# Four text transformer layers, joint image-text attention and a gated expert network

A Trainium2 kernel in raw Bass, and a series of changes to it. Each change is traced through the code, then its result is given.

Each engine runs its own instruction stream, and counting semaphores alone order the streams. Text attention runs in a loop over four layers; joint attention then takes two units per batch, image rows and text rows, through the same `attend_pe`, `attend_act` and `attend_dve` pipeline. In it PE forms masked scores in PSUM banks 0 to 3, DVE takes the row maximum, ACT takes the exponential into `probs`, PE transposes that into banks 4 and 5 and multiplies by the values in bank 6, and DVE divides by the denominator column. During joint attention ACT and Pool also split the expert weights into `w_hi` and `w_lo`, while Pool spreads the keys by head. The expert loop then runs three trips of two chunks, each chunk over 16 routed experts and one shared one, and adds the transposed result to `x_tok`.

## The inputs

The reference program's inputs, by name, type and shape:

~~~text
x: float32 [16, 1, 128, 128]
x_txt: int32 [16, 77]
mask_BS_f1_0: float32 [16, 77]
L0_tok_W1_w: float32 [128, 256]
L0_tok_W1_b: float32 [128]
L0_tok_W1_sw: float32 [128, 256]
L0_tok_W1_sb: float32 [128]
L0_tok_W2_w: float32 [128, 256]
L0_tok_W2_b: float32 [128]
L0_tok_W2_sw: float32 [128, 256]
L0_tok_W2_sb: float32 [128]
L0_tok_W3_w: float32 [128, 128]
L0_tok_W3_b: float32 [128]
L0_tok_eps_in1: float32 [256]
L0_tok_eps_out1: float32 [128]
L0_tok_eps_in2: float32 [256]
L0_tok_eps_out2: float32 [128]
L0_txt_item_emb: float32 [100001, 128]
L0_txt_pos_emb: float32 [200, 128]
L0_txt_Wq: float32 [4, 128, 128]
L0_txt_bq: float32 [4, 128]
L0_txt_Wk: float32 [4, 128, 128]
L0_txt_bk: float32 [4, 128]
L0_txt_Wv: float32 [4, 128, 128]
L0_txt_bv: float32 [4, 128]
L0_txt_Wo: float32 [4, 128, 128]
L0_txt_bo: float32 [4, 128]
L0_txt_ln1_g: float32 [4, 128]
L0_txt_ln1_b: float32 [4, 128]
L0_txt_ln2_g: float32 [4, 128]
L0_txt_ln2_b: float32 [4, 128]
L0_txt_W1: float32 [4, 128, 512]
L0_txt_b1: float32 [4, 512]
L0_txt_W2: float32 [4, 512, 128]
L0_txt_b2: float32 [4, 128]
L0_txt_lnf_g: float32 [128]
L0_txt_lnf_b: float32 [128]
L0_attn_w_qkv: float32 [384, 128]
L0_attn_b_qkv: float32 [384]
L0_attn_w_u: float32 [128, 128]
L0_attn_b_u: float32 [128]
L0_attn_w_out: float32 [128, 128]
L0_attn_b_out: float32 [128]
L0_ffn_gate_w: float32 [16, 128]
L0_ffn_expert_bias: float32 [16]
L0_ffn_shared_gate_up: float32 [256, 128]
L0_ffn_shared_down: float32 [128, 128]
L0_ffn_expert_gate_up: float32 [16, 256, 128]
L0_ffn_expert_down: float32 [16, 128, 128]
~~~

## The kernel

This version passes the check below. Parts that the changes do not touch are left out, as marked.

~~~python
from contextlib import ExitStack
import numpy as np
import concourse.bass as bass
from concourse import mybir
F32 = mybir.dt.float32
F32R = mybir.dt.float32r
BF16 = mybir.dt.bfloat16
I32 = mybir.dt.int32
U32 = mybir.dt.uint32
ALU = mybir.AluOpType
ACT = mybir.ActivationFunctionType
AX = mybir.AxisListType
P = 128
D = 128
B = 16
NH, HD = 8, 16
VW = HD + 1
LAYERS = 4
S_IMG, S_TXT = 64, 77
S_ALL = S_IMG + S_TXT
K_JOINT = S_ALL // 2 + 1
IMG_TILES = B * S_IMG // P
TXT_TOKENS = B * S_TXT
TXT_TILES = -(-TXT_TOKENS // P)
TILES = IMG_TILES + TXT_TILES
LAST_ROWS = TXT_TOKENS - (TXT_TILES - 1) * P
COLS = TILES * P
T0 = IMG_TILES * P
FF = 4
E = 16
CHUNK_TILES = 3
CHUNK = CHUNK_TILES * P
CHUNKS = TILES // CHUNK_TILES
EW = 3 * D
STAGE = 4
EPS = 1e-5
FAR = -1e30
Q_SCALE = 1.0 / np.sqrt(HD)
EXP_CAP = 30.0
def groups_of(first, count):
    return [(t, min(4, first + count - t)) for t in range(first, first + count, 4)]
TXT_GROUPS = groups_of(IMG_TILES, TXT_TILES)
ALL_GROUPS = groups_of(0, TILES)
NG = len(TXT_GROUPS)
NA = len(ALL_GROUPS)
C_ID, C_CAUSAL, C_JOINT, C_MASKL, C_HEAD, C_POS = 0, 128, 205, 276, 353, 361
C_IOTA = 489
C_ALL = 505
PAD_ROW = 96
V_G1, V_B1, V_BQ, V_BK, V_G2, V_B2, V_BF = 0, 1, 2, 3, 4, 5, 6
V_ALL = 10
R_BV, R_BO, R_B2 = 0, 128, 256
JV_BQ, JV_BK, JV_BU = 0, 1, 2
JR_BV, JR_BO, JR_W3B, JR_FG, JR_FB, JR_EB = 0, 128, 256, 384, 512, 640
JR_ALL = 656
class Unit:
    def __init__(self, nq, nk, qcol, kslot, vals, mask_l, mask_r, c_off, kexp_no):
        self.nq, self.nk, self.qcol, self.kslot, self.vals = nq, nk, qcol, kslot, vals
        self.mask_l, self.mask_r, self.c_off, self.kexp_no = mask_l, mask_r, c_off, kexp_no
class Passed:
    def __init__(self, l):
        self.l = l
    def __call__(self, k):
        return self.l * B + k
    def group(self, g):
        return self.l * (B // 4) + g
class Norms:
    def __init__(self, groups, norms):
        self.groups, self.norms = groups, norms
    def __call__(self, k):
        return self.groups + k
    def norm(self):
        return self.norms + 1
def build(nc, a, out):
    ctx = ExitStack()
    with ctx:
        def sb(name, shape, dt=F32):
            return ctx.enter_context(nc.sbuf_tensor(name, shape, dt))
        def sem(name):
            return ctx.enter_context(nc.semaphore(name))
# ... lines 81 to 99 left out
        mv = sb("mv", [P, TILES, 2])
        wait_carrier = sb("wait_carrier", [1, 1])
        veps = sb("veps", [P, TILES])
        rstd = sb("rstd", [P, TILES])
        k_exp = sb("k_exp", [P, 2, NH * S_TXT])
        v_joint = sb("v_joint", [P, B, NH, VW])
        probs = sb("probs", [P, 2, 2, 4 * S_TXT])
        probsT = sb("probsT", [P, 2, 2, 4 * S_TXT])
        pad_in = probsT[:].rearrange("p a b k -> p (a b k)")
        neg_max = sb("neg_max", [P, 2, NH], BF16)
        r_den = sb("r_den", [P, NH])
        ctx_sb_t = sb("ctx_sb_t", [P, 2, D])
        jw = sb("jw", [P, 5 * D])
        jvec = sb("jvec", [P, 3])
        jrow = sb("jrow", [P, JR_ALL])
        idx = sb("idx", [P, TXT_TILES], I32)
        w_gate = sb("w_gate", [P, E])
        select = sb("select", [P, E, P], F32R)
        gateT = sb("gateT", [P, COLS], F32R)
# ... lines 119 to 124 left out
        def after_keys(k):
            n = TILES * E
            return kT[:, k * n:(k + 1) * n].rearrange("p (t e) -> p t e", t=TILES)
        aff, route, route2, route3 = (after_keys(k) for k in range(4))
        with ExitStack() as early:
            def sbe(name, shape, dt=F32):
                return early.enter_context(nc.sbuf_tensor(name, shape, dt))
# ... lines 132 to 158 left out
        ps = ctx.enter_context(nc.psum_tensor("ps", [P, 8, 512], F32))
# ... lines 160 to 193 left out
        xn_ready = sem("xn_ready")
        xT_psum = sem("xT_psum")
        hT_sb = sem("hT_sb")
        q_psum, k_psum, v_psum, u_psum = sem("q_psum"), sem("k_psum"), sem("v_psum"), sem("u_psum")
        q_sb, k_sb, v_sb, u_sb = sem("q_sb"), sem("k_sb"), sem("v_sb"), sem("u_sb")
        kexp_sb = sem("kexp_sb")
        bias_added = sem("bias_added")
        scores_psum = sem("scores_psum")
        max_sb = sem("max_sb")
        shifted_psum = sem("shifted_psum")
        probs_sb = sem("probs_sb")
        pTa_psum, pTb_psum = sem("pTa_psum"), sem("pTb_psum")
        pTa_sb, pTb_sb = sem("pTa_sb"), sem("pTb_sb")
        o_psum = sem("o_psum")
        rden_sb = sem("rden_sb")
        ctx_sb = sem("ctx_sb")
        c_psum = sem("c_psum")
        ctxT_sb = sem("ctxT_sb")
        wo_psum = sem("wo_psum")
# ... lines 213 to 231 left out
        s_out = sem("s_out")
        def kview(slot, nk):
            return k_exp[:, slot, 0:NH * nk].rearrange("p (h k) -> p h k", h=NH)
        def text_units():
            return [Unit(S_TXT, S_TXT, T0 + b * S_TXT, kview(b % 2, S_TXT), v_txt[:, b],
                         mask_l_bf[0:PAD_ROW + 1, :], txt_mask[0:PAD_ROW + 1, b, :],
                         (b % 4) * S_TXT, b) for b in range(B)]
        def joint_units():
            units = []
            for b in range(B):
                keys = kview(b % 2, K_JOINT)
                units.append(Unit(S_IMG, S_IMG, b * S_IMG, keys, v_joint[:, b], ident_bf[0:S_IMG, :],
                                  txt_mask[0:S_IMG, 0, 0:S_IMG], (b % 2) * S_IMG, b))
                units.append(Unit(S_TXT, K_JOINT, T0 + b * S_TXT, keys, v_joint[:, b], ident_bf[0:S_TXT, :],
                                  joint_mask[0:S_TXT, :], 2 * S_IMG + (b % 2) * S_TXT, b))
            return units
        def scores_at(i, u):
            s = 2 * (i % 2)
            return ps[0:u.nq, s:s + 2, 0:4 * u.nk]
        def attend_pe(pe, units, at, kexp_at):
            n = len(units)
            for i in range(n + 3):
                if i < n:
                    u = units[i]
                    pe.wait_ge(kexp_sb, kexp_at(u.kexp_no + 1))
                    if i >= 2:
                        pe.wait_ge(probs_sb, at(i - 1))
                    for half in range(2):
                        s = 2 * (i % 2) + half
                        dst = ps[0:u.nq, s, 0:4 * u.nk]
                        nc.tensor.matmul(dst, qT[:, u.qcol:u.qcol + u.nq],
                                         u.kslot[:, 4 * half:4 * half + 4, 0:u.nk],
                                         start=True, stop=False, skip_group_check=True)
                        last = nc.tensor.matmul(dst, u.mask_l[:, 0:u.nq],
                                                u.mask_r.unsqueeze(1).broadcast_to([u.mask_r.shape[0], 4, u.nk]),
                                                start=False, stop=False, skip_group_check=True)
                    last.then_inc(scores_psum, 1)
                if 0 <= i - 1 < n:
                    u, j = units[i - 1], i - 1
                    pe.wait_ge(probs_sb, at(j + 1))
                    if j >= 1:
                        pe.wait_ge(pTa_sb, at(j))
                    for h in range(NH):
                        if h == 4 and j >= 1:
                            pe.wait_ge(pTb_sb, at(j))
                        last = nc.tensor.transpose(
                            ps[0:u.nk, 4 + h // 4, (h % 4) * u.nq:(h % 4 + 1) * u.nq],
                            probs[0:u.nq, j % 2, h // 4, (h % 4) * u.nk:(h % 4 + 1) * u.nk],
                            ident[0:u.nq, 0:u.nq])
                        if h % 4 == 3:
                            last.then_inc((pTa_psum, pTb_psum)[h // 4], 1)
                if 0 <= i - 2 < n:
                    u, j = units[i - 2], i - 2
                    pe.wait_ge(pTa_sb, at(j + 1))
                    if j >= 1:
                        pe.wait_ge(ctx_sb, at(j))
                    for h in range(NH):
                        if h == 4:
                            pe.wait_ge(pTb_sb, at(j + 1))
                        last = nc.tensor.matmul(
                            ps[0:u.nq, 6, h * VW:(h + 1) * VW],
                            probsT[0:u.nk, j % 2, h // 4, (h % 4) * u.nq:(h % 4 + 1) * u.nq],
                            u.vals[0:u.nk, h, :], start=True, stop=True)
                    last.then_inc(o_psum, 1)
                if i < n:
                    u = units[i]
                    pe.wait_ge(max_sb, at(i + 1))
                    for half in range(2):
                        s = 2 * (i % 2) + half
                        last = nc.tensor.matmul(
                            ps[0:u.nq, s, 0:4 * u.nk], ident_bf[0:u.nq, 0:u.nq],
                            neg_max[0:u.nq, i % 2, 4 * half:4 * half + 4].unsqueeze(2)
                            .broadcast_to([u.nq, 4, u.nk]),
                            start=False, stop=True, skip_group_check=True)
                    last.then_inc(shifted_psum, 1)
                if 0 <= i - 3 < n:
                    u, j = units[i - 3], i - 3
                    pe.wait_ge(ctx_sb, at(j + 1))
                    if j % 4 == 0 and j >= 4:
                        pe.wait_ge(ctxT_sb, at.group(j // 4))
                    nc.tensor.transpose(ps[:, 7, u.c_off:u.c_off + u.nq], ctx_sb_t[0:u.nq, j % 2, :],
                                        ident[0:u.nq, 0:u.nq]).then_inc(c_psum, 1)
        def attend_act(act, units, at, evict_ctx, beside=lambda i: None):
            n = len(units)
            for i in range(n + 3):
                if 0 <= i - 1 < n:
                    u, j = units[i - 1], i - 1
                    act.wait_ge(pTb_psum, at(j + 1))
                    if j >= 2:
                        act.wait_ge(o_psum, at(j - 1))
                    nc.scalar.activation(probsT[0:u.nk, j % 2, 1, 0:4 * u.nq], ps[0:u.nk, 5, 0:4 * u.nq],
                                         ACT.Copy).then_inc(pTb_sb, 1)
                if i < n:
                    u = units[i]
                    act.wait_ge(shifted_psum, at(i + 1))
                    if i >= 2:
                        act.wait_ge(pTb_psum, at(i - 1))
                    nc.scalar.activation(probs[0:u.nq, i % 2, :, 0:4 * u.nk], scores_at(i, u),
                                         ACT.Exp).then_inc(probs_sb, 1)
                if 0 <= i - 3 < n and (i - 3) % 4 == 3:
                    act.wait_ge(c_psum, at(i - 2))
                    evict_ctx((i - 3) // 4)
                beside(i)
        def attend_dve(dve, units, at):
            n = len(units)
            for i in range(n + 2):
                if i < n:
                    u = units[i]
                    dve.wait_ge(scores_psum, at(i + 1))
                    nc.vector.tensor_reduce(
                        neg_max[0:u.nq, i % 2, :].rearrange("p (a h) -> p a h", a=2),
                        scores_at(i, u).rearrange("p a (h k) -> p a h k", h=4),
                        AX.X, ALU.max, negate=True).then_inc(max_sb, 1)
                if 0 <= i - 1 < n:
                    u, j = units[i - 1], i - 1
                    dve.wait_ge(pTa_psum, at(j + 1))
                    if j >= 2:
                        dve.wait_ge(o_psum, at(j - 1))
                    nc.vector.tensor_copy(probsT[0:u.nk, j % 2, 0, 0:4 * u.nq],
                                          ps[0:u.nk, 4, 0:4 * u.nq]).then_inc(pTa_sb, 1)
                if 0 <= i - 2 < n:
                    u, j = units[i - 2], i - 2
                    dve.wait_ge(o_psum, at(j + 1))
                    o = ps[0:u.nq, 6, 0:NH * VW].rearrange("p (h w) -> p h w", h=NH)
                    nc.vector.reciprocal(r_den[0:u.nq, :], o[:, :, HD]).then_inc(rden_sb, 1)
                    dve.wait_ge(rden_sb, at(j + 1))
                    if j >= 2:
                        dve.wait_ge(c_psum, at(j - 1))
                    nc.vector.tensor_tensor(
                        ctx_sb_t[0:u.nq, j % 2, :].rearrange("p (h w) -> p h w", h=NH), o[:, :, 0:HD],
                        r_den[0:u.nq, :].unsqueeze(2).broadcast_to([u.nq, NH, HD]),
                        ALU.mult).then_inc(ctx_sb, 1)
        def spread_keys(slot, nk, parts):
            at, dst = 0, kview(slot, nk)
            for col, n in parts:
                last = nc.gpsimd.tensor_tensor(
                    dst[:, :, at:at + n], kT[:, col:col + n].unsqueeze(1).broadcast_to([P, NH, n]),
                    head_mask.unsqueeze(2).broadcast_to([P, NH, n]), ALU.mult)
                at += n
            last.then_inc(kexp_sb, 1)
# ... lines 372 to 388 left out
        def norm_pool(pool, groups, at):
            for k, (t0, nt) in enumerate(groups):
                s = slice(t0, t0 + nt)
                pool.wait_ge(ln_mv, at(k + 1))
                nc.gpsimd.tensor_tensor(veps[:, s], mv[:, s, 1], eps_t[:, s], ALU.add).then_inc(ln_eps, 1)
                pool.wait_ge(ln_eps, at(k + 1))
                nc.gpsimd.tensor_tensor(rstd[:, s], veps[:, s], half_t[:, s], ALU.pow).then_inc(ln_rstd, 1)
        def norm_pe(pe, groups, xn_at, banks):
            for k, (t0, nt) in enumerate(groups):
                pe.wait_ge(xn_ready, xn_at(k + 1))
                for t in range(t0, t0 + nt):
                    last = nc.tensor.transpose(ps[:, banks[k], (t - t0) * P:(t - t0 + 1) * P],
                                               x_norm[:, t, :], ident)
                last.then_inc(xT_psum, 1)
        def project_tokens(weights, src, t0, nt, b):
            for t in range(t0, t0 + nt):
                last = nc.tensor.matmul(ps[:, b, (t - t0) * P:(t - t0 + 1) * P], src[:, t * P:(t + 1) * P],
                                        weights, start=True, stop=True)
            return last
        def row_of(r, n, rows=P):
            return r[0:rows].unsqueeze(1).broadcast_to([rows, n, r.shape[1]])
        block = ctx.enter_context(nc.Block())
        @block.sync
        def _(sp):
# ... lines 413 to 417 left out
            sp.dma_start(noise[:, 0:6], a["noise_cols"]).then_inc(s_tokin, 16)
            sp.dma_start(noise[:, 6:6 + 2 * D], a["noise_rows"].broadcast_to([P, 2 * D])).then_inc(s_tokin, 16)
            sp.dma_start(tok_w[:].rearrange("p m c o -> p (m c o)"), a["tok_w"]).then_inc(s_tokin, 16)
            sp.dma_start(tok_sw[:].rearrange("p m c o -> p (m c o)"), a["tok_sw"]).then_inc(s_tokin, 16)
            sp.dma_start(tok_w3[:], a["tok_w3"]).then_inc(s_tokin, 16)
            sp.dma_start(tok_b[:], a["tok_b"]).then_inc(s_tokin, 16)
            sp.dma_start(patches[:].rearrange("p c t -> p (c t)"), a["patches"]).then_inc(s_tokin, 16)
            sp.dma_start(jrow[:], a["jrow"].broadcast_to([P, JR_ALL])).then_inc(s_joint, 16)
            sp.dma_start(pad_in[PAD_ROW:PAD_ROW + 1, :], a["pad_row"]).then_inc(s_txtin, 16)
            sp.dma_start(pad_col[0:S_TXT, :], a["pad_col"]).then_inc(s_txtin, 16)
# ... lines 428 to 432 left out
            sp.dma_start(vec[:], a["vec"][0:P, :]).then_inc(s_vec, 16)
            sp.dma_start(row[:], a["row"][0:1, :].broadcast_to([P, 3 * D])).then_inc(s_row, 16)
            sp.dma_start(w_o_t[:], a["w_o"][0:P, :]).then_inc(s_wo, 16)
            sp.dma_start(w_1_t[:], a["w_1"][0:P, :]).then_inc(s_w1, 16)
            sp.dma_start(w_2_t[:].rearrange("p f d -> p (f d)"), a["w_2"][0:P, :]).then_inc(s_w2, 16)
            with sp.Fori(1, LAYERS) as l:
# ... lines 439 to 447 left out
                sp.wait_ge(bias_added, l * 2)
                sp.dma_start(row[:], a["row"][bass.ds(l, 1), :].broadcast_to([P, 3 * D])).then_inc(s_row, 16)
                sp.wait_ge(w2_psum, l * NG)
                sp.dma_start(w_2_t[:].rearrange("p f d -> p (f d)"), a["w_2"][bass.ds(lo, P), :]
# ... lines 452 to 454 left out
            for e in range(E + 1):
                if e >= STAGE:
                    sp.wait_ge(wlo_sb, e - STAGE + 1)
                    sp.wait_ge(whi_sb, e - STAGE + 1)
                sp.dma_start(w_stage[:, e % STAGE, :], a["w_exp"][e * P:(e + 1) * P, :]
                             ).then_inc(s_expert[e % STAGE], 16)
            with sp.Fori(0, CHUNKS) as c:
                sp.wait_ge(final_sb, c + 2)
# ... lines 463 to 466 left out
        def _(pool):
# ... lines 468 to 483 left out
            with pool.Fori(0, LAYERS) as l:
                norm_pool(pool, TXT_GROUPS, lambda k: l * (2 * NG) + k)
                for b in range(B):
# ... lines 487 to 491 left out
                    if b == 3:
                        pool.wait_ge(xn_ready, l * (2 * NG) + NG)
                        pool.wait_ge(s_row, l * 16 + 16)
                        nc.gpsimd.tensor_tensor(x_tok[:, IMG_TILES:, :], x_tok[:, IMG_TILES:, :],
                                                row_of(row[:, R_BO:R_BO + D], TXT_TILES),
                                                ALU.add).then_inc(bias_added, 1)
                norm_pool(pool, TXT_GROUPS, lambda k: l * (2 * NG) + NG + k)
                pool.wait_ge(xn_ready, l * (2 * NG) + 2 * NG)
                nc.gpsimd.tensor_tensor(x_tok[:, IMG_TILES:, :], x_tok[:, IMG_TILES:, :],
                                        row_of(row[:, R_B2:R_B2 + D], TXT_TILES),
                                        ALU.add).then_inc(bias_added, 1)
            base = LAYERS * 2 * NG
            norm_pool(pool, TXT_GROUPS, lambda k: base + k)
            norm_pool(pool, ALL_GROUPS, lambda k: base + NG + k)
            for b in range(B):
                if b == 0:
                    pool.wait_ge(k_sb, LAYERS * NG + NA)
                if b >= 2:
                    pool.wait_ge(scores_psum, LAYERS * B + 2 * (b - 1))
                spread_keys(b % 2, K_JOINT, [(b * S_IMG, S_IMG), (T0 + b * S_TXT, K_JOINT - S_IMG)])
                if b == 3:
                    pool.wait_ge(xn_ready, base + NG + NA)
                    pool.wait_ge(s_joint, 48)
                    nc.gpsimd.tensor_tensor(x_tok[:], x_tok[:], row_of(jrow[:, JR_BO:JR_BO + D], TILES),
                                            ALU.add).then_inc(bias_added, 1)
                for e in range(max(b - 2, 0), b - 1 if b < B - 1 else E + 1):
                    pool.wait_ge(whi_sb, e + 1)
                    nc.gpsimd.tensor_tensor(w_lo[:, e, :], w_stage[:, e % STAGE, :], w_hi[:, e, :].bitcast(F32),
                                            ALU.subtract).then_inc(wlo_sb, 1)
            norm_pool(pool, ALL_GROUPS, lambda k: base + NG + NA + k)
            for g, (t0, nt) in enumerate(ALL_GROUPS):
                s = slice(t0 * P, (t0 + nt) * P)
                pool.wait_ge(hhi_sb, g + 1)
                nc.gpsimd.tensor_tensor(h_lo[:, s], hT[:, s], h_hi[:, s].bitcast(F32),
                                        ALU.subtract).then_inc(hlo_sb, 1)
# ... lines 527 to 535 left out
        def _(act):
# ... lines 537 to 548 left out
            def text_ctx(g):
                w = 4 * S_TXT
                nc.scalar.activation(ctxT[:, T0 + g * w:T0 + (g + 1) * w], ps[:, 7, 0:w],
                                     ACT.Copy).then_inc(ctxT_sb, 1)
            def joint_ctx(g):
                wi, wt = 2 * S_IMG, 2 * S_TXT
                nc.scalar.activation(ctxT[:, g * wi:(g + 1) * wi], ps[:, 7, 0:wi], ACT.Copy)
                nc.scalar.activation(ctxT[:, T0 + g * wt:T0 + (g + 1) * wt], ps[:, 7, wi:wi + wt],
                                     ACT.Copy).then_inc(ctxT_sb, 1)
            def norm_out(groups, at, banks, gain, shift):
                for k, (t0, nt) in enumerate(groups):
                    act.wait_ge(xT_psum, at(k + 1))
                    dst, src = hT[:, t0 * P:(t0 + nt) * P], ps[:, banks[k], 0:nt * P]
                    if gain is None:
                        ins = nc.scalar.activation(dst, src, ACT.Copy)
                    else:
                        ins = nc.scalar.activation(dst, src, ACT.Identity, bias=shift, scale=gain)
                    ins.then_inc(hT_sb, 1)
# ... lines 567 to 588 left out
            for g, (t0, nt) in enumerate(ALL_GROUPS):
                act.wait_ge(k_psum, LAYERS * NG + g + 1)
                nc.scalar.activation(kT[:, t0 * P:(t0 + nt) * P], ps[:, 6, 0:nt * P], ACT.Identity,
                                     bias=jvec[:, JV_BK:JV_BK + 1]).then_inc(k_sb, 1)
                act.wait_ge(u_psum, g + 1)
                nc.scalar.activation(uT[:, t0 * P:(t0 + nt) * P], ps[:, 7, 0:nt * P], ACT.Identity,
                                     bias=jvec[:, JV_BU:JV_BU + 1]).then_inc(u_sb, 1)
            def split_weights(i):
                if i >= 2 and i % 2 == 0:
                    e = i // 2 - 1
                    act.wait_ge(s_expert[e % STAGE], 16 * (e // STAGE + 1))
                    nc.scalar.activation(w_hi[:, e, :], w_stage[:, e % STAGE, :], ACT.Copy).then_inc(whi_sb, 1)
            attend_act(act, joint_units(), lambda k: LAYERS * B + k, joint_ctx, split_weights)
            act.wait_ge(ctxT_sb, LAYERS * 4 + 8)
            for g, (t0, nt) in enumerate(ALL_GROUPS):
                nc.scalar.activation(hT[:, t0 * P:(t0 + nt) * P], ctxT[:, t0 * P:(t0 + nt) * P],
                                     ACT.Silu).then_inc(silu_ctx, 1)
            norm_out(ALL_GROUPS, lambda k: base + NA + k, (0, 1, 2, 3, 4), None, None)
            for g, (t0, nt) in enumerate(ALL_GROUPS):
                s = slice(t0 * P, (t0 + nt) * P)
                act.wait_ge(hT_sb, base + NA + g + 1)
                nc.scalar.activation(h_hi[:, s], hT[:, s], ACT.Copy).then_inc(hhi_sb, 1)
            act.wait_ge(lg_psum, 1)
            nc.scalar.activation(kT[:, 0:TILES * E], ps[:, 5, 0:TILES * E],
                                 ACT.Sigmoid).then_inc(aff_sb, 1)
            for g, (t0, nt) in enumerate(ALL_GROUPS):
                act.wait_ge(gT_psum, g + 1)
                nc.scalar.activation(gateT[0:2 * E, t0 * P:(t0 + nt) * P], ps[0:2 * E, (6, 7, 0, 1, 2)[g], 0:nt * P],
                                     ACT.Copy).then_inc(gT_sb, 1)
            n = 2 * (E + 1)
            with act.Fori(0, CHUNKS // 2) as c:
                for p in range(n + 4):
                    if p < n:
                        act.wait_ge(g_psum, c * n + (p + 1))
                        if p >= 2:
                            act.wait_ge(su_sb, c * n + (p - 1))
                        nc.scalar.activation(silu_t[:, p % 2, :], ps[:, p % 2, 0:CHUNK],
                                             ACT.Silu).then_inc(silu_sb, 1)
                    if 0 <= p - 1 < n:
                        j = p - 1
                        act.wait_ge(hg_sb, c * n + (j + 1))
                        if j >= 2:
                            act.wait_ge(d_psum, c * n + (j - 1))
                        nc.scalar.activation(hg_hi[:, j % 2, :], hg_t[:, j % 2, :], ACT.Copy).then_inc(hghi_sb, 1)
                    if p >= 3 and (p - 3) % (E + 1) == E:
                        k = (p - 3) // (E + 1)
                        act.wait_ge(d_psum, c * n + (k + 1) * (E + 1))
                        if k == 1:
                            act.wait_ge(oT_psum, c * 2 + 1)
                        nc.scalar.activation(oT_t[:], ps[:, 6 + k, 0:CHUNK], ACT.Copy).then_inc(oT_sb, 1)
        @block.tensor
        def _(pe):
            pe.wait_ge(tokw_ready, 1)
            pe.wait_ge(s_const, 16)
            for c in range(2):
                for m in range(2):
                    for h in range(2):
                        last = nc.tensor.matmul(ps[:, 2 * m + c, :], tok_w[:, m, h, :],
                                                patches[:, h, c * 512:(c + 1) * 512],
                                                start=(h == 0), stop=(h == 1))
# ... lines 649 to 655 left out
            with pe.Fori(0, LAYERS) as l:
                norm_pe(pe, TXT_GROUPS, lambda k: l * (2 * NG) + k, (0, 1, 2))
                pe.wait_ge(s_wqkv, l * 16 + 16)
                for g, (t0, nt) in enumerate(TXT_GROUPS):
                    pe.wait_ge(hT_sb, l * (2 * NG) + (g + 1))
                    rhs = hT[:, t0 * P:(t0 + nt) * P]
                    nc.tensor.matmul(ps[:, 3 + g, 0:nt * P], w_qkv_t[:, 0:D], rhs,
                                     start=True, stop=True).then_inc(q_psum, 1)
                    nc.tensor.matmul(ps[:, (6, 7, 0)[g], 0:nt * P], w_qkv_t[:, D:2 * D], rhs,
                                     start=True, stop=True).then_inc(k_psum, 1)
                for j in range(4):
                    if j >= 2:
# ... lines 668 to 697 left out
                def ffn_out(g):
                    t0, nt = TXT_GROUPS[g]
                    pe.wait_ge(gelu_sb, l * (NG * FF) + FF * (g + 1))
                    for t in range(nt):
                        for f in range(FF):
                            last = nc.tensor.matmul(ps[:, 3 + g, t * P:(t + 1) * P],
                                                    gelu_t[:, g % 2, f, t * P:(t + 1) * P], w_2_t[:, f, :],
                                                    start=(f == 0), stop=(f == FF - 1))
                    last.then_inc(w2_psum, 1)
# ... lines 707 to 717 left out
            for g, (t0, nt) in enumerate(ALL_GROUPS):
                pe.wait_ge(hT_sb, base + g + 1)
                rhs = hT[:, t0 * P:(t0 + nt) * P]
                for m, b, psum_sem, sb_sem in ((0, 5, q_psum, q_sb), (1, 6, k_psum, k_sb), (3, 7, u_psum, u_sb)):
# ... lines 722 to 724 left out
                    nc.tensor.matmul(ps[:, b, 0:nt * P], jw[:, m * D:(m + 1) * D], rhs,
                                     start=True, stop=True).then_inc(psum_sem, 1)
            for j in range(4):
                for b in range(4 * j, 4 * j + 4):
# ... lines 729 to 759 left out
            n = 2 * (E + 1)
            def split_product(dst, w, e, x_hi, x_lo, start=True, stop=True):
                nc.tensor.matmul(dst, w_lo[:, e, w * D:(w + 1) * D], x_hi, start=start, stop=False)
                nc.tensor.matmul(dst, w_hi[:, e, w * D:(w + 1) * D], x_hi, start=False, stop=False)
                return nc.tensor.matmul(dst, w_hi[:, e, w * D:(w + 1) * D], x_lo, start=False, stop=stop)
            with pe.Fori(0, CHUNKS // 2) as c:
                for p in range(n + 4):
                    k, e = divmod(p, E + 1)
                    if p < n:
# ... lines 769 to 777 left out
                        if e < E:
                            if p >= 2:
                                pe.wait_ge(hg_sb, c * n + (p - 1))
                            nc.tensor.matmul(ps[:, 4 + p % 2, 0:CHUNK], select[:, e, :], gateT[:, tok],
                                             start=True, stop=True).then_inc(gb_psum, 1)
                    if 0 <= p - 2 < n:
                        j = p - 2
                        kj, ej = divmod(j, E + 1)
                        pe.wait_ge(hglo_sb, c * n + (j + 1))
                        if ej == 0 and kj == 0:
                            pe.wait_ge(final_sb, c * 2 + 1)
                        split_product(ps[:, 6 + kj, 0:CHUNK], 2, ej, hg_hi[:, j % 2, :], hg_lo[:, j % 2, :],
                                      start=(ej == 0), stop=(ej == E)).then_inc(d_psum, 1)
                    if p >= 4 and (p - 4) % (E + 1) == E:
                        kj = (p - 4) // (E + 1)
                        pe.wait_ge(oT_sb, c * 2 + (kj + 1))
                        for t in range(CHUNK_TILES):
                            last = nc.tensor.transpose(ps[:, 6 + kj, t * P:(t + 1) * P],
                                                       oT_t[:, t * P:(t + 1) * P], ident)
                        last.then_inc(oT_psum, 1)
        @block.vector
        def _(dve):
            chain = [0]
            def link(ins):
                chain[0] += 1
                ins.then_inc(s_dve, 1)
                dve.wait_ge(s_dve, chain[0])
            dve.wait_ge(s_const, 16)
            dve.wait_ge(s_txtin, 32)
            nc.vector.tensor_copy(ident_bf[:], ident)
            nc.vector.tensor_copy(mask_l_bf[:], const[:, C_MASKL:C_MASKL + S_TXT])
            nc.vector.tensor_copy(joint_mask[:], const[:, C_JOINT:C_JOINT + K_JOINT])
# ... lines 810 to 833 left out
            dve.wait_ge(s_joint, 48)
            nc.vector.tensor_tensor(tok_w[:], tok_w[:], tok_sw[:], ALU.add).then_inc(tokw_ready, 1)
            nc.vector.tensor_tensor(pos_b[:], const[:, C_POS:C_POS + D], jrow[:, JR_W3B:JR_W3B + D], ALU.add)
            dve.wait_ge(s_gather, 16 * TXT_TILES)
# ... lines 838 to 840 left out
            nc.vector.tensor_tensor(x_tok[0:LAST_ROWS, TILES - 1, :], x_tok[0:LAST_ROWS, TILES - 1, :],
                                    x_norm[0:LAST_ROWS, TILES - 1, :], ALU.add).then_inc(x_upd, 1)
            for c in range(2):
                dve.wait_ge(tok_psum, c + 1)
                nc.vector.tensor_scalar(gelu_t[:, 0, 2 * c + 1, :], ps[:, c, :], tok_bn[:, 0:1], EXP_CAP,
                                        ALU.add, ALU.min).then_inc(tok_min, 1)
            for c in range(2):
                dve.wait_ge(tok_exp, c + 1)
# ... lines 849 to 856 left out
                nc.vector.scalar_tensor_tensor(gelu_t[:, 1, c, :], ps[:, 2 + c, :], tok_bn[:, 1:2], t,
                                               ALU.add, ALU.mult).then_inc(tok_mid, 1)
            for c in range(2):
                dve.wait_ge(tok_out, c + 1)
                nc.vector.tensor_tensor(x_tok[:, 4 * c:4 * c + 4, :],
                                        ps[:, 4 + c, :].rearrange("p (t d) -> p t d", t=4),
                                        row_of(pos_b[:], 4), ALU.add).then_inc(img_ready, 1)
            def add_back(groups, signal, psum_at, psum_sem):
                for g, (t0, nt) in enumerate(groups):
                    dve.wait_ge(psum_sem, psum_at(g + 1))
                    nc.vector.tensor_tensor(x_tok[:, t0:t0 + nt, :], x_tok[:, t0:t0 + nt, :],
                                            ps[:, 3 + g, 0:nt * P].rearrange("p (t d) -> p t d", t=nt),
                                            ALU.add).then_inc(signal, 1)
            with dve.Fori(0, LAYERS) as l:
                dve.wait_ge(x_upd, l * (2 * NG) + 1)
# ... lines 872 to 879 left out
                for j in range(4):
                    dve.wait_ge(v_psum, l * 4 + (j + 1))
                    nc.vector.tensor_tensor(
                        v_txt[0:S_TXT, 4 * j:4 * j + 4, :, 0:HD],
                        ps[0:S_TXT, 1 + j, :].rearrange("p (b h w) -> p b h w", b=4, w=HD),
                        row[0:S_TXT, R_BV:R_BV + D].rearrange("p (h w) -> p h w", w=HD).unsqueeze(1)
                        .broadcast_to([S_TXT, 4, NH, HD]), ALU.add).then_inc(v_sb, 1)
                attend_dve(dve, text_units(), lambda k: l * B + k)
                dve.wait_ge(bias_added, l * 2 + 1)
# ... lines 889 to 909 left out
            for j in range(4):
                dve.wait_ge(v_psum, LAYERS * 4 + j + 1)
                nc.vector.tensor_tensor(
                    v_joint[0:K_JOINT, 4 * j:4 * j + 4, :, 0:HD],
                    ps[0:K_JOINT, 1 + j, :].rearrange("p (b h w) -> p b h w", b=4, w=HD),
                    jrow[0:K_JOINT, JR_BV:JR_BV + D].rearrange("p (h w) -> p h w", w=HD).unsqueeze(1)
                    .broadcast_to([K_JOINT, 4, NH, HD]), ALU.add).then_inc(v_sb, 1)
            attend_dve(dve, joint_units(), lambda k: LAYERS * B + k)
            for g, (t0, nt) in enumerate(ALL_GROUPS):
# ... lines 919 to 951 left out
            with dve.Fori(0, CHUNKS // 2) as c:
                for p in range(n + 4):
                    if p < n:
# ... lines 955 to 957 left out
                        if shared:
                            dve.wait_ge(hglo_sb, c * n + (p - 1))
                        ins = nc.vector.tensor_tensor((hg_t if shared else su_t)[:, p % 2, :], silu_t[:, p % 2, :],
                                                      ps[:, 2 + p % 2, 0:CHUNK], ALU.mult)
                        ins.then_inc(su_sb, 1)
                        if shared:
                            dve.wait_ge(su_sb, c * n + (p + 1))
                            nc.vector.memset(wait_carrier[:], 0.0).then_inc(hg_sb, 1)
                        else:
                            dve.wait_ge(gb_psum, c * (2 * E) + (p - p // (E + 1) + 1))
                            dve.wait_ge(su_sb, c * n + (p + 1))
                            if p >= 2:
                                dve.wait_ge(hglo_sb, c * n + (p - 1))
                            nc.vector.tensor_tensor(hg_t[:, p % 2, :], su_t[:, p % 2, :],
                                                    ps[:, 4 + p % 2, 0:CHUNK], ALU.mult).then_inc(hg_sb, 1)
                    if p >= 4 and (p - 4) % (E + 1) == E:
                        k = (p - 4) // (E + 1)
                        dve.wait_ge(oT_psum, c * 2 + (k + 1))
                        xs = x_tok[:, bass.ds(c * (2 * CHUNK_TILES) + k * CHUNK_TILES, CHUNK_TILES), :]
                        nc.vector.tensor_tensor(
                            xs, xs, ps[:, 6 + k, 0:CHUNK].rearrange("p (t d) -> p t d", t=CHUNK_TILES),
                            ALU.add).then_inc(final_sb, 1)
_NAMES = ["const", "tokens", "tokens_end", "noise_cols", "noise_rows", "tok_w", "tok_sw", "tok_w3", "tok_b", "patches",
          "pad_row", "pad_col", "pos", "item_emb", "w_qkv", "w_o", "w_1", "w_2", "vec", "row", "jw", "jvec",
          "jrow", "w_exp", "w_gate"]
def constants():
# ... lines 984 to 997 left out
    c[:, C_POS:C_POS + D] = np.tile(pe, (P // S_IMG, 1))
    return c
def kernel(**inputs):
# ... lines 1001 to 1003 left out
    def t(name):
        return f[name]
    def halves(w):
        return w.T.reshape(2, P, D).transpose(1, 0, 2)
    def col(name, n=1):
        return t(name).reshape(n, P).T
# ... lines 1010 to 1049 left out
    for name in _NAMES:
        v = np.ascontiguousarray(arrays[name])
        given["in_" + name] = v
        aps[name] = nc.dram_tensor("in_" + name, v.shape, mybir.dt.from_np(v.dtype), kind="ExternalInput").ap()
    out = nc.dram_tensor("out_tokens", (COLS, D), F32, kind="ExternalOutput").ap()
# ... lines 1055 to 1058 left out
~~~

## The check

Each version is built for the chip and then run in the instruction-level simulator with its race detector on. The run must end, and the outputs must be finite and agree with the reference within bounds. A version can fail by a data race (a PSUM bank conflict among them), a semaphore race, a deadlock, NaN or inf, wrong values, a read of memory that it has not written, or a refusal by the build. The simulator fills memory that was never written with NaN and refuses most reads of bytes that still belong to an earlier tile.

## Change 1, to the kernel above

~~~diff
--- before.py
+++ after.py
@@ -106,7 +106,7 @@
         probs = sb("probs", [P, 2, 2, 4 * S_TXT])
         probsT = sb("probsT", [P, 2, 2, 4 * S_TXT])
         pad_in = probsT[:].rearrange("p a b k -> p (a b k)")
-        neg_max = sb("neg_max", [P, 2, NH], BF16)
+        neg_max = sb("neg_max", [P, 2, NH])
         r_den = sb("r_den", [P, NH])
         ctx_sb_t = sb("ctx_sb_t", [P, 2, D])
         jw = sb("jw", [P, 5 * D])
@@ -200,7 +200,7 @@
         bias_added = sem("bias_added")
         scores_psum = sem("scores_psum")
         max_sb = sem("max_sb")
-        shifted_psum = sem("shifted_psum")
+        shifted_sb = sem("shifted_sb")
         probs_sb = sem("probs_sb")
         pTa_psum, pTb_psum = sem("pTa_psum"), sem("pTb_psum")
         pTa_sb, pTb_sb = sem("pTa_sb"), sem("pTb_sb")
@@ -264,7 +264,7 @@
                                          start=True, stop=False, skip_group_check=True)
                         last = nc.tensor.matmul(dst, u.mask_l[:, 0:u.nq],
                                                 u.mask_r.unsqueeze(1).broadcast_to([u.mask_r.shape[0], 4, u.nk]),
-                                                start=False, stop=False, skip_group_check=True)
+                                                start=False, stop=True, skip_group_check=True)
                     last.then_inc(scores_psum, 1)
                 if 0 <= i - 1 < n:
                     u, j = units[i - 1], i - 1
@@ -293,17 +293,6 @@
                             probsT[0:u.nk, j % 2, h // 4, (h % 4) * u.nq:(h % 4 + 1) * u.nq],
                             u.vals[0:u.nk, h, :], start=True, stop=True)
                     last.then_inc(o_psum, 1)
-                if i < n:
-                    u = units[i]
-                    pe.wait_ge(max_sb, at(i + 1))
-                    for half in range(2):
-                        s = 2 * (i % 2) + half
-                        last = nc.tensor.matmul(
-                            ps[0:u.nq, s, 0:4 * u.nk], ident_bf[0:u.nq, 0:u.nq],
-                            neg_max[0:u.nq, i % 2, 4 * half:4 * half + 4].unsqueeze(2)
-                            .broadcast_to([u.nq, 4, u.nk]),
-                            start=False, stop=True, skip_group_check=True)
-                    last.then_inc(shifted_psum, 1)
                 if 0 <= i - 3 < n:
                     u, j = units[i - 3], i - 3
                     pe.wait_ge(ctx_sb, at(j + 1))
@@ -323,10 +312,8 @@
                                          ACT.Copy).then_inc(pTb_sb, 1)
                 if i < n:
                     u = units[i]
-                    act.wait_ge(shifted_psum, at(i + 1))
-                    if i >= 2:
-                        act.wait_ge(pTb_psum, at(i - 1))
-                    nc.scalar.activation(probs[0:u.nq, i % 2, :, 0:4 * u.nk], scores_at(i, u),
+                    act.wait_ge(shifted_sb, at(i + 1))
+                    nc.scalar.activation(probs[0:u.nq, i % 2, :, 0:4 * u.nk], probs[0:u.nq, i % 2, :, 0:4 * u.nk],
                                          ACT.Exp).then_inc(probs_sb, 1)
                 if 0 <= i - 3 < n and (i - 3) % 4 == 3:
                     act.wait_ge(c_psum, at(i - 2))
@@ -342,6 +329,14 @@
                         neg_max[0:u.nq, i % 2, :].rearrange("p (a h) -> p a h", a=2),
                         scores_at(i, u).rearrange("p a (h k) -> p a h k", h=4),
                         AX.X, ALU.max, negate=True).then_inc(max_sb, 1)
+                    dve.wait_ge(max_sb, at(i + 1))
+                    if i >= 2:
+                        dve.wait_ge(pTb_psum, at(i - 1))
+                    nc.vector.tensor_tensor(
+                        probs[0:u.nq, i % 2, :, 0:4 * u.nk].rearrange("p a (h k) -> p a h k", h=4),
+                        scores_at(i, u).rearrange("p a (h k) -> p a h k", h=4),
+                        neg_max[0:u.nq, i % 2, :].rearrange("p (a h) -> p a h", a=2).unsqueeze(3)
+                        .broadcast_to([u.nq, 2, 4, u.nk]), ALU.add).then_inc(shifted_sb, 1)
                 if 0 <= i - 1 < n:
                     u, j = units[i - 1], i - 1
                     dve.wait_ge(pTa_psum, at(j + 1))
~~~

The shift by the row maximum moves from a PE matmul on the score banks to a DVE `tensor_tensor` that writes `probs`, with `neg_max` in fp32 and the exponential computed in place. Two things are to be checked: whether the wait on `pTb_psum` covers every earlier read of the `probs` slot being written, and whether `probs_sb` still orders the score banks' reuse after both DVE reads.

The DVE add of unit `i` writes `probs` slot `i % 2`, last used by unit `i - 2`. PE read that slot in eight transposes, and the one at `h = 7` brings `pTb_psum` to `at(i - 1)`, the count DVE waits for. The Trainium skill, page "TensorE: Matmul & The Clock Gate", says matmuls complete in program order, so this increment covers all eight. They had waited for `probs_sb`, so the in-place `ACT.Exp` of that unit is finished too. Units 0 and 1 have no such wait, but their `scores_psum` counts follow every transpose of the previous phase on PE.

During attention, score banks `2 * (i % 2)` and the next are read only by DVE: first `tensor_reduce`, then the add behind `dve.wait_ge(max_sb, at(i + 1))`. The add raises `shifted_sb`, ACT waits for that count, and its exponential raises `probs_sb`. So `pe.wait_ge(probs_sb, at(i - 1))` follows both reads of unit `i - 2`. The same chain frees the `neg_max` slot. The add has one PSUM input, the scores.

Verdict: it passes the check.

Result: the version passed the check.

## Change 2, on top of change 1

~~~diff
--- before.py
+++ after.py
@@ -255,7 +255,7 @@
                     u = units[i]
                     pe.wait_ge(kexp_sb, kexp_at(u.kexp_no + 1))
                     if i >= 2:
-                        pe.wait_ge(probs_sb, at(i - 1))
+                        pe.wait_ge(shifted_sb, at(i - 1))
                     for half in range(2):
                         s = 2 * (i % 2) + half
                         dst = ps[0:u.nq, s, 0:4 * u.nk]
~~~

In `attend_pe` the score matmuls of a unit, from the third on, wait for `shifted_sb` instead of `probs_sb` before they overwrite their two banks. Two things are to be checked: whether the `shifted_sb` count waited for comes after the last read of those banks by any engine, and whether every other ordering that the `probs_sb` wait gave is still supplied.

For each unit DVE makes the only two reads of the score banks: `tensor_reduce`, which raises `max_sb`, and the add, which waits for `max_sb` and raises `shifted_sb`. ACT's exponential works on `probs` alone. Unit `i` overwrites the banks of unit `i - 2`, whose add brings `shifted_sb` to `at(i - 1)`, the count in the new line. The matmuls therefore follow both reads.

The old wait asked for `probs_sb` at `at(i - 1)`. In step `i - 1` the transpose block has `j = i - 2` and issues `pe.wait_ge(probs_sb, at(j + 1))`, the same count, earlier in PE's stream. For `i = 2` this is step 1 with `j = 0`, so every unit that had the old wait still stands behind an equal one. That exponential itself waited for `shifted_sb` at `at(i - 1)`, so the new wait is already met and cannot stall PE. The DVE write into a `probs` slot waits for `pTb_psum`, raised by transposes that waited for `probs_sb`. A `neg_max` slot is rewritten only after `scores_psum` of unit `i`, behind the new wait.

Verdict: it passes the check.

Result: the version passed the check.

## Change 3, to the kernel above

~~~diff
--- before.py
+++ after.py
@@ -514,7 +514,7 @@
                     pool.wait_ge(s_joint, 48)
                     nc.gpsimd.tensor_tensor(x_tok[:], x_tok[:], row_of(jrow[:, JR_BO:JR_BO + D], TILES),
                                             ALU.add).then_inc(bias_added, 1)
-                for e in range(max(b - 2, 0), b - 1 if b < B - 1 else E + 1):
+                for e in (b, b + 1) if b == B - 1 else (b,):
                     pool.wait_ge(whi_sb, e + 1)
                     nc.gpsimd.tensor_tensor(w_lo[:, e, :], w_stage[:, e % STAGE, :], w_hi[:, e, :].bitcast(F32),
                                             ALU.subtract).then_inc(wlo_sb, 1)
@@ -595,9 +595,9 @@
                                      bias=jvec[:, JV_BU:JV_BU + 1]).then_inc(u_sb, 1)
             def split_weights(i):
                 if i >= 2 and i % 2 == 0:
-                    e = i // 2 - 1
-                    act.wait_ge(s_expert[e % STAGE], 16 * (e // STAGE + 1))
-                    nc.scalar.activation(w_hi[:, e, :], w_stage[:, e % STAGE, :], ACT.Copy).then_inc(whi_sb, 1)
+                    for e in range(i // 2 - 1, i // 2 + (i == 2 * B)):
+                        act.wait_ge(s_expert[e % STAGE], 16 * (e // STAGE + 1))
+                        nc.scalar.activation(w_hi[:, e, :], w_stage[:, e % STAGE, :], ACT.Copy).then_inc(whi_sb, 1)
             attend_act(act, joint_units(), lambda k: LAYERS * B + k, joint_ctx, split_weights)
             act.wait_ge(ctxT_sb, LAYERS * 4 + 8)
             for g, (t0, nt) in enumerate(ALL_GROUPS):
@@ -617,7 +617,7 @@
                                      ACT.Copy).then_inc(gT_sb, 1)
             n = 2 * (E + 1)
             with act.Fori(0, CHUNKS // 2) as c:
-                for p in range(n + 4):
+                for p in range(n + 5):
                     if p < n:
                         act.wait_ge(g_psum, c * n + (p + 1))
                         if p >= 2:
@@ -630,8 +630,8 @@
                         if j >= 2:
                             act.wait_ge(d_psum, c * n + (j - 1))
                         nc.scalar.activation(hg_hi[:, j % 2, :], hg_t[:, j % 2, :], ACT.Copy).then_inc(hghi_sb, 1)
-                    if p >= 3 and (p - 3) % (E + 1) == E:
-                        k = (p - 3) // (E + 1)
+                    if p >= 4 and (p - 4) % (E + 1) == E:
+                        k = (p - 4) // (E + 1)
                         act.wait_ge(d_psum, c * n + (k + 1) * (E + 1))
                         if k == 1:
                             act.wait_ge(oT_psum, c * 2 + 1)
@@ -788,8 +788,8 @@
                             pe.wait_ge(final_sb, c * 2 + 1)
                         split_product(ps[:, 6 + kj, 0:CHUNK], 2, ej, hg_hi[:, j % 2, :], hg_lo[:, j % 2, :],
                                       start=(ej == 0), stop=(ej == E)).then_inc(d_psum, 1)
-                    if p >= 4 and (p - 4) % (E + 1) == E:
-                        kj = (p - 4) // (E + 1)
+                    if p >= 3 and (p - 3) % (E + 1) == E:
+                        kj = (p - 3) // (E + 1)
                         pe.wait_ge(oT_sb, c * 2 + (kj + 1))
                         for t in range(CHUNK_TILES):
                             last = nc.tensor.transpose(ps[:, 6 + kj, t * P:(t + 1) * P],
@@ -970,8 +970,8 @@
                                 dve.wait_ge(hglo_sb, c * n + (p - 1))
                             nc.vector.tensor_tensor(hg_t[:, p % 2, :], su_t[:, p % 2, :],
                                                     ps[:, 4 + p % 2, 0:CHUNK], ALU.mult).then_inc(hg_sb, 1)
-                    if p >= 4 and (p - 4) % (E + 1) == E:
-                        k = (p - 4) // (E + 1)
+                    if p >= 3 and (p - 3) % (E + 1) == E:
+                        k = (p - 3) // (E + 1)
                         dve.wait_ge(oT_psum, c * 2 + (k + 1))
                         xs = x_tok[:, bass.ds(c * (2 * CHUNK_TILES) + k * CHUNK_TILES, CHUNK_TILES), :]
                         nc.vector.tensor_tensor(
~~~

The Pool takes the `w_lo` of experts 0 to 14 at an earlier batch, `split_weights` takes two experts at `i == 2 * B`, and the `oT_t` copy, transposes and final add change pipeline steps. Two things are to be checked: whether each `whi_sb` wait can be met before Pool's next `spread_keys`, and whether PE's `oT_sb` wait can be met without matmuls that PE issues later.

At `b = 0` the new Pool loop takes `e = 0` and issues `pool.wait_ge(whi_sb, e + 1)`, count 1, before the `spread_keys` of `b = 1`. The first increment of `whi_sb` comes from `split_weights(2)`, which `attend_act` calls as `beside(i)` at the end of step 2. ACT opens step 2 with `act.wait_ge(pTb_psum, at(j + 1))` for `j = 1`. PE transposes unit 1 in its own step 2, behind `pe.wait_ge(kexp_sb, kexp_at(u.kexp_no + 1))` for unit 2. `joint_units` makes two units per batch, so unit 2 has `kexp_no` 1 and needs the second key spread; Pool has done one.

The circle is closed: Pool waits for ACT's split, ACT for PE's transposes of unit 1, PE for Pool's second spread.

The `oT_sb` place holds a second circle. PE waits in step 19, while ACT copies in step 20, after `g_psum` reaches `c * n + 21`, the count of step 20's gate product. PE and ACT reach that loop only after joint attention, so the first circle stops them.

Verdict: it deadlocks.

Result: the version deadlocked.

~~~text
DeadlockException: Deadlock detected!
simulate(): machine quiescent with 20 timeline(s) still parked — deadlock:
  core 0 I-129: parked on SemWait { wait: SyncWait { sync_type: semaphore, id: 113, ant_name: Some("wlo_sb"), wait_mode: sem_ge_imm, wait_value: Some(1), wait_reg: None }, receive_overhead_ns: 0 }
  core 0 I-2424: parked on SemWait { wait: SyncWait { sync_type: semaphore, id: 152, ant_name: Some("kexp_sb"), wait_mode: sem_ge_imm, wait_value: Some(66), wait_reg: None }, receive_overhead_ns: 12 }
  core 0 I-388: parked on SemWait { wait: SyncWait { sync_type: semaphore, id: 112, ant_name: Some("whi_sb"), wait_mode: sem_ge_imm, wait_value: Some(1), wait_reg: None }, receive_overhead_ns: 35 }
[cut]
~~~

## Change 4, on top of change 2

~~~diff
--- before.py
+++ after.py
@@ -264,7 +264,7 @@
                                          start=True, stop=False, skip_group_check=True)
                         last = nc.tensor.matmul(dst, u.mask_l[:, 0:u.nq],
                                                 u.mask_r.unsqueeze(1).broadcast_to([u.mask_r.shape[0], 4, u.nk]),
-                                                start=False, stop=True, skip_group_check=True)
+                                                start=False, stop=False, skip_group_check=True)
                     last.then_inc(scores_psum, 1)
                 if 0 <= i - 1 < n:
                     u, j = units[i - 1], i - 1
~~~

The mask matmul in `attend_pe`, the last matmul into each score bank for a unit, now has `stop=False`, so no matmul of the group carries `stop=True`. Two things are to be checked: whether the DVE reads of `scores_at` get complete sums without a closing `stop`, and whether the next `start=True` matmul in that bank overwrites what the unclosed group left.

Each score bank gets two matmuls per unit: the scores with `start=True, stop=False`, then the mask with `start=False` and now `stop=False`. `last.then_inc(scores_psum, 1)` sits on the mask matmul of `half = 1`. PE's matmuls complete in program order, so the count DVE waits for covers all four matmuls. The Trainium skill, page "PSUM — Partial Sum Buffer", reports that the end flag behaves as no flag and that a synchronised read inside an open group is allowed. `tensor_reduce` and the add read complete sums.

With or without the end flag, written bits stay set until a `start=True` matmul clears them, over the whole 2 KiB bank on the quadrants it writes, so later phases find the same bits as before. Unit `i + 2` opens the bank with such a matmul on `ps[0:u.nq, s, 0:4 * u.nk]`, so it overwrites, and its mask matmul adds onto those same elements. Its wait for `shifted_sb` at `at(i + 1)` puts that opening behind both DVE reads of unit `i`. Both matmuls carry `skip_group_check=True`.

Verdict: it passes the check.

Result: the version passed the check.

## Change 5, to the kernel above

~~~diff
--- before.py
+++ after.py
@@ -617,7 +617,7 @@
                                      ACT.Copy).then_inc(gT_sb, 1)
             n = 2 * (E + 1)
             with act.Fori(0, CHUNKS // 2) as c:
-                for p in range(n + 4):
+                for p in range(n + 5):
                     if p < n:
                         act.wait_ge(g_psum, c * n + (p + 1))
                         if p >= 2:
@@ -788,8 +788,8 @@
                             pe.wait_ge(final_sb, c * 2 + 1)
                         split_product(ps[:, 6 + kj, 0:CHUNK], 2, ej, hg_hi[:, j % 2, :], hg_lo[:, j % 2, :],
                                       start=(ej == 0), stop=(ej == E)).then_inc(d_psum, 1)
-                    if p >= 4 and (p - 4) % (E + 1) == E:
-                        kj = (p - 4) // (E + 1)
+                    if p >= 3 and (p - 3) % (E + 1) == E:
+                        kj = (p - 3) // (E + 1)
                         pe.wait_ge(oT_sb, c * 2 + (kj + 1))
                         for t in range(CHUNK_TILES):
                             last = nc.tensor.transpose(ps[:, 6 + kj, t * P:(t + 1) * P],
@@ -970,8 +970,8 @@
                                 dve.wait_ge(hglo_sb, c * n + (p - 1))
                             nc.vector.tensor_tensor(hg_t[:, p % 2, :], su_t[:, p % 2, :],
                                                     ps[:, 4 + p % 2, 0:CHUNK], ALU.mult).then_inc(hg_sb, 1)
-                    if p >= 4 and (p - 4) % (E + 1) == E:
-                        k = (p - 4) // (E + 1)
+                    if p >= 3 and (p - 3) % (E + 1) == E:
+                        k = (p - 3) // (E + 1)
                         dve.wait_ge(oT_psum, c * 2 + (k + 1))
                         xs = x_tok[:, bass.ds(c * (2 * CHUNK_TILES) + k * CHUNK_TILES, CHUNK_TILES), :]
                         nc.vector.tensor_tensor(
~~~

In the expert loop PE's `oT_t` transposes and DVE's final add move one pipeline step earlier, the ACT copy stays in place, and the ACT loop gains one step. Two things are to be checked: whether the ACT copy at that step can finish using only what PE issued before its `oT_sb` wait, and whether the extra ACT step leaves all semaphore counts unchanged.

Here `E + 1` is 17 and `n` is 34. PE's first transposes now stand in step 19, where ACT's copy for `k = 0` also stands. Before the copy, ACT waits in step 19 for `g_psum` at `c * n + 20`, `su_sb` at `c * n + 18`, `hg_sb` at `c * n + 19` and `d_psum` at `c * n + 17`. PE's `if p < n:` block runs 34 times a trip for 34 gate products, so the 20th is issued in step 19 ahead of the `oT_sb` wait. The 17th `d_psum` is from PE's step 18. The other two come from DVE's steps 17 and 18, before its add waits for `oT_psum` in step 19. The copy runs and frees PE, then DVE. For `k = 1` all three meet in step 36: `d_psum` reached `c * n + 34` in PE's step 35, and `oT_psum` reached `c * 2 + 1` in step 19.

The extra ACT step is `p = 38`. There `38 < 34` and `37 < 34` are false, and `35 % 17` is 1, so no instruction is issued. `oT_sb` still rises twice a trip, as PE's waits count.

Verdict: it passes the check.

Result: the version passed the check.

## Change 6, on top of change 2

~~~diff
--- before.py
+++ after.py
@@ -106,7 +106,7 @@
         probs = sb("probs", [P, 2, 2, 4 * S_TXT])
         probsT = sb("probsT", [P, 2, 2, 4 * S_TXT])
         pad_in = probsT[:].rearrange("p a b k -> p (a b k)")
-        neg_max = sb("neg_max", [P, 2, NH])
+        neg_max = sb("neg_max", [P, 2, NH], BF16)
         r_den = sb("r_den", [P, NH])
         ctx_sb_t = sb("ctx_sb_t", [P, 2, D])
         jw = sb("jw", [P, 5 * D])
~~~

The buffer `neg_max` becomes bf16 again, so the DVE reduce writes a rounded negative maximum and the DVE add reads it beside fp32 scores. Two things are to be checked: whether the rounding of `neg_max` cancels between the numerators and the denominator of each softmax row, and whether the `tensor_tensor` may take a bf16 operand with fp32 scores and an fp32 output.

`tensor_reduce` writes one `neg_max` value per row and head, and the add reads it through `.broadcast_to([u.nq, 2, 4, u.nk])`, so all `u.nk` scores of that row and head get the same rounded number. If rounding moves it by d, every exponential there carries the factor e^d. Both `o[:, :, 0:HD]` and `o[:, :, HD]` are sums over those exponentials. `r_den` is the reciprocal of the latter, and `ctx_sb_t` is the product, so the factor cancels. With 8 significant bits, a maximum just under 64 moves by at most 0.125, which keeps the exponentials in range.

The reduce writes SBUF, so the four-byte rule for PSUM writes does not reach it. In the add, the scores are fp32 in PSUM, `neg_max` is bf16 in SBUF and `probs` is fp32 in SBUF, so only one input is from PSUM. The Vector engine converts each stream on reading and computes in FP32, so the operands need not share a dtype. No matmul reads `neg_max` in the version it starts from, and all waits stand as they were.

Verdict: it passes the check.

Result: the version passed the check.

## Change 7, to the kernel above

~~~diff
--- before.py
+++ after.py
@@ -264,7 +264,7 @@
                                          start=True, stop=False, skip_group_check=True)
                         last = nc.tensor.matmul(dst, u.mask_l[:, 0:u.nq],
                                                 u.mask_r.unsqueeze(1).broadcast_to([u.mask_r.shape[0], 4, u.nk]),
-                                                start=False, stop=False, skip_group_check=True)
+                                                start=False, stop=True, skip_group_check=True)
                     last.then_inc(scores_psum, 1)
                 if 0 <= i - 1 < n:
                     u, j = units[i - 1], i - 1
~~~

The mask matmul in `attend_pe` now has `stop=True`, although the `neg_max` matmul still adds to the same score bank afterwards with `start=False`. Two things are to be checked: whether the `neg_max` matmul still accumulates onto the scores after a `stop=True`, and whether the build and the simulator accept a `start=False` matmul on a closed group under `skip_group_check=True`.

Between the mask matmul and the `neg_max` matmul of unit `i`, PE issues the transposes of unit `i - 1` into banks 4 and 5 and the value matmuls of unit `i - 2` into bank 6. The score banks are `2 * (i % 2)` and the next, always within 0 to 3. The Trainium skill, page "PSUM — Partial Sum Buffer", says the end flag behaves as no flag, and written bits stay set until a `start=True` matmul clears them in its own bank. Nothing clears banks 0 to 3 in between. The score matmul set the bits of `ps[0:u.nq, s, 0:4 * u.nk]`, and the `neg_max` matmul writes exactly that range, so it adds.

All three matmuls of the group, the `neg_max` one included, carry `skip_group_check=True`, so the sequence of start and stop is not checked for them. The simulator follows the written bits, which `stop` does not touch. `pe.wait_ge(max_sb, at(i + 1))` still puts the third matmul after DVE's reduce, and ACT still waits for `shifted_psum`, raised by that third matmul.

Verdict: it passes the check.

Result: the version passed the check.
